# A change to a kernel

A Trainium2 kernel in Tile for eight cores. Each change is traced through the code before it is run; then its result is given, and at the end why.

## The inputs

From the reference program:

~~~python
kernel_name = 'mk_decoder_preln_d1_seqx_r4_aa304b'
~~~

The reference program's inputs, by name, type and shape, before any split over the cores:

~~~text
x: bfloat16 [16, 256, 512]
ctx_2048: bfloat16 [16, 256, 512]
L0_attn_qkv_w: bfloat16 [3072, 512]
L0_attn_qkv_b: bfloat16 [3072]
L0_attn_out_w: bfloat16 [512, 2048]
L0_attn_out_b: bfloat16 [512]
L0_attn_sinks: bfloat16 [32]
L0_xattn_ssm_kernel: bfloat16 [32, 512]
L0_xattn_D: bfloat16 [32]
L0_ffn_factors: bfloat16 [8, 512, 512]
L0_ffn_bias: bfloat16 [512]
~~~

## The kernel

This version passes the check below.

~~~python
import contextlib
import math
import ml_dtypes
import numpy as np
import concourse.bass as bass
import concourse.tile as tile
from concourse import mybir
BF = mybir.dt.bfloat16
F32 = mybir.dt.float32
ALU = mybir.AluOpType
ACTF = mybir.ActivationFunctionType
AX = mybir.AxisListType
EPS = 1e-5
HI, LO = 1e26, 1e-26
def input_shard_spec():
    c = ("core_a", "core_b", "hbm")
    return {
        "x": (c, None, None),
        "L0_attn_out_w": (None, c),
        "L0_ffn_factors": (None, None, c),
    }
def _rope_tables():
    HD, T = 64, 256
    freq = 150000.0 ** (np.arange(0, HD, 2, dtype=np.float32) / HD)
    conc = 0.1 * math.log(32.0) + 1.0
    d_half = HD // 2
    low = d_half * math.log(256 / (32.0 * 2 * math.pi)) / math.log(150000.0)
    high = d_half * math.log(256 / (1.0 * 2 * math.pi)) / math.log(150000.0)
    interp = 1.0 / (32.0 * freq)
    extrap = 1.0 / freq
    ramp = np.clip((np.arange(d_half, dtype=np.float32) - low) / (high - low), 0.0, 1.0)
    mask = 1.0 - ramp
    inv = interp * (1.0 - mask) + extrap * mask
    fr = np.outer(np.arange(T, dtype=np.float32), inv)
    cos = (np.cos(fr) * conc).astype(np.float32).T
    sin = (np.sin(fr) * conc).astype(np.float32).T
    cos = np.tile(cos, (4, 1))
    sin = np.tile(sin, (4, 1))
    return cos, sin
def _consts():
    ident = np.eye(128, dtype=np.float32)
    perm = np.zeros((128, 128), np.float32)
    for r in range(8):
        for h in range(2):
            for i in range(8):
                perm[r * 16 + h * 8 + i, i * 16 + h * 8 + r] = 1.0
    R = np.zeros((64, 64), np.float32)
    for f in range(32):
        R[f, 32 + f] = -1.0
        R[32 + f, f] = 1.0
    R2 = np.kron(np.eye(2, dtype=np.float32), R)
    rT = R2.T.copy()
    rr = R2.copy()
    cos, sin = _rope_tables()
    return np.concatenate([ident, perm, rT, rr, cos, sin, ident[::-1], perm.T], axis=1)
def kernel(tc, ins, outs):
    nc = tc.nc
    ins = {k: v[tuple(slice(None) for _ in v.shape)] for k, v in ins.items()}
    outs = [v[tuple(slice(None) for _ in v.shape)] for v in outs]
    x, ctx = ins["x"], ins["ctx_2048"]
    qkv_w, qkv_b = ins["L0_attn_qkv_w"], ins["L0_attn_qkv_b"]
    out_w, out_b = ins["L0_attn_out_w"], ins["L0_attn_out_b"]
    sinks, ssm, Dv = ins["L0_attn_sinks"], ins["L0_xattn_ssm_kernel"], ins["L0_xattn_D"]
    fac, fbias = ins["L0_ffn_factors"], ins["L0_ffn_bias"]
    out = outs[0]
    G8 = [list(range(8))]
    cst_np = _consts().astype(ml_dtypes.bfloat16)
    cst_dram = nc.inline_tensor(cst_np, name="cst")
    with contextlib.ExitStack() as es:
        P1 = es.enter_context(tc.tile_pool(name="p1", bufs=1))
        PS = es.enter_context(tc.tile_pool(name="ps_s", bufs=3, space=bass.MemoryType.PSUM))
        PA = es.enter_context(tc.tile_pool(name="ps_a", bufs=2, space=bass.MemoryType.PSUM))
        W2 = es.enter_context(tc.tile_pool(name="w2", bufs=2))
        W4 = es.enter_context(tc.tile_pool(name="w4", bufs=4))
        W6 = es.enter_context(tc.tile_pool(name="w6", bufs=6))
        W8 = es.enter_context(tc.tile_pool(name="w8", bufs=8))
        W1 = es.enter_context(tc.tile_pool(name="w1", bufs=1))
        DR = es.enter_context(tc.tile_pool(name="dr", bufs=1, space=bass.MemoryType.DRAM))
        K1 = tc.tile_pool(name="k1", bufs=1)
        K1c = K1.__enter__()
        def psum(shape, dt=F32, tag="ps"):
            return PA.tile(shape, dt, name="ps", tag=tag)
        def psum_s(shape, dt=F32):
            return PS.tile(shape, dt, name="pss", tag="S")
        def rev(a, n, w):
            return bass.AP(tensor=a.tensor, offset=a.offset + w - 1, ap=[list(a.ap[0]), [w, n], [-1, w]])
        cst = P1.tile([128, cst_np.shape[1]], BF, name="cst")
        nc.scalar.dma_start(out=cst[:, 0:256], in_=cst_dram[:, 0:256])
        w_sb = K1c.tile([128, 3, 512], BF, name="w_sb", tag="w_sb")
        pid = nc.scalar.partition_id()
        G_, e_ = pid // 2, pid % 2
        nc.scalar.dma_start(out=w_sb[:, 2, :], in_=qkv_w[bass.ds(G_ * 128 + e_ * 512 + 2048, 128), :])
        nc.scalar.dma_start(out=w_sb[:, 0, :], in_=qkv_w[bass.ds(G_ * 512 + e_ * 128, 128), :])
        nc.scalar.dma_start(out=w_sb[:, 1, :], in_=qkv_w[bass.ds(G_ * 512 + e_ * 128 + 256, 128), :])
        k_sb = K1c.tile([32, 512], BF, name="k_sb")
        nc.sync.dma_start(out=k_sb[:], in_=ssm[:, :])
        d_sb = K1c.tile([32, 1], BF, name="d_sb")
        nc.sync.dma_start(out=d_sb[:], in_=Dv.rearrange("(h o) -> h o", o=1))
        ps_ = nc.sync.partition_id()
        pg_ = nc.gpsimd.partition_id()
        ctx_sb = K1c.tile([128, 4, 512], BF, name="ctx_sb")
        for tt in range(4):
            src = ctx[:, bass.ds(pg_ * 16 + 128 * (tt % 2), 16), :].rearrange("(r b) p d -> b r p d", b=2)
            nc.gpsimd.dma_start(out=ctx_sb[:, tt, :], in_=src[tt // 2])
        x_sb = P1.tile([128, 4, 512], BF, name="x_sb")
        xf = x.rearrange("b (f p) d -> p (b f) d", p=128)
        nc.sync.dma_start(out=x_sb[:, 0:2, :], in_=xf[:, 0:2, :])
        kp = K1c.tile([32, 640], BF, name="kp")
        nc.vector.memset(kp[:, 512:640], 0.0)
        nc.vector.tensor_copy(out=kp[:, 0:512], in_=rev(k_sb[:], 1, 512))
        nc.vector.tensor_tensor(out=kp[:, 511:512], in0=k_sb[:, 0:1], in1=d_sb[:], op=ALU.add)
        kp_dram = DR.tile([32, 640], BF, name="kp_dram")
        nc.sync.dma_start(out=kp_dram[:, :], in_=kp[:])
        T = K1c.tile([128, 4, 512], BF, name="T")
        for z in range(2):
            kt = kp_dram[bass.ds(ps_ * 2 + 16 * z, 2), :]
            nc.sync.dma_start(
                out=T[:, 2 * z : 2 * z + 2, :],
                in_=bass.AP(tensor=kt.tensor, offset=kt.offset, ap=[[1, 128], [640, 2], [1, 512]]))
        nc.sync.dma_start(out=cst[:, 256:], in_=cst_dram[:, 256:])
        ident = cst[:, 0:128]
        perm = cst[:, 128:256]
        rT = cst[:, 256:384]
        rr = cst[:, 384:512]
        cos = cst[:, 512:768][:, None, :].broadcast_to([128, 2, 256])
        sin = cst[:, 768:1024][:, None, :].broadcast_to([128, 2, 256])
        anti = cst[:, 1024:1152]
        permT = cst[:, 1152:1280]
        b2d = K1c.tile([20, 128], BF, name="b2d")
        for s in range(2):
            nc.sync.dma_start(
                out=b2d[0:16, s * 64 : s * 64 + 64],
                in_=bass.AP(
                    tensor=qkv_b.tensor, offset=qkv_b.offset + s * 256, ap=[[512, 4], [64, 4], [1, 64]]
                ),
            )
        nc.sync.dma_start(
            out=b2d[16:20, :],
            in_=bass.AP(tensor=qkv_b.tensor, offset=qkv_b.offset + 2048, ap=[[128, 4], [1, 128]]),
        )
        def bcast_row(name, src, off, n, t_=None):
            if t_ is None:
                t_ = P1.tile([128, n], BF, name=name)
            nc.sync.dma_start(
                out=t_[:],
                in_=bass.AP(tensor=src.tensor, offset=src.offset + off, ap=[[0, 128], [1, n]]),
            )
            return t_
        vb = bcast_row("vb", qkv_b, 2560, 512)
        snk = bcast_row("snk", sinks, 0, 32)
        WC = [P1.tile([128, 8, 4, 128], BF, name=f"WC{i}", tag=f"big{i}") for i in range(3)]
        OWT = P1.tile([128, 8, 2, 512], BF, name="OWT")
        FA = P1.tile([128, 8, 4, 64], BF, name="FA")
        wt_my = [K1c.tile([128, 4, 128], BF, name=f"wt_my{i}") for i in range(3)]
        owt_my = K1c.tile([128, 2, 512], BF, name="owt_my")
        f_my = K1c.tile([128, 4, 64], BF, name="f_my")
        ps = psum_s([128, 4, 128], BF)
        for k in range(4):
            nc.tensor.transpose(ps[:, k, :], w_sb[:, 2, k * 128 : k * 128 + 128], ident)
        nc.scalar.copy(out=wt_my[2][:], in_=ps[:])
        for s in range(2):
            ps = psum_s([128, 4, 128], BF)
            for k in range(4):
                nc.tensor.transpose(ps[:, k, :], w_sb[:, s, k * 128 : k * 128 + 128], ident)
            for m in range(2):
                nc.vector.tensor_copy(
                    out=wt_my[m][:, :, s * 64 : s * 64 + 64], in_=ps[:, :, m * 64 : m * 64 + 64])
        ow_sb = K1c.tile([128, 4, 256], BF, name="ow_sb", tag="w_sb")
        f_sb = K1c.tile([128, 8, 4, 64], BF, name="f_sb")
        def send(cc, i, dst, src):
            return cc.remote_dma_broadcast_einops(
                dst[:], src[:], remote_sem=cc.sems[i], repeat="R p k c -> S p R k c")
        with tc.collective(
            replica_groups=G8, shared_outs=[w[:] for w in WC], sems=3
        ) as cc:
            for i, (dst, src) in enumerate(((WC[2], wt_my[2]), (WC[0], wt_my[0]), (WC[1], wt_my[1]))):
                cc.wait_inc(cc.sems[i], send(cc, i, dst, src), acquire=[dst[:]])
        ob = P1.tile([128, 512], BF, name="ob")
        fb = P1.tile([128, 512], BF, name="fb")
        def late_loads():
            gate = WC[1][:, 7, 0, 0:8]
            nc.gpsimd.tensor_copy(out=ow_sb[:, 0, 0:1], in_=gate[:, 0:1])
            nc.gpsimd.tensor_copy(out=f_sb[:, :, 0, 0], in_=gate[:, 0:8])
            nc.gpsimd.tensor_copy(out=ob[:, 0:1], in_=gate[:, 0:1])
            nc.gpsimd.tensor_copy(out=x_sb[:, 2, 0:1], in_=gate[:, 0:1])
            nc.sync.dma_start(out=x_sb[:, 2:4, :], in_=xf[:, 2:4, :])
            nc.gpsimd.tensor_copy(out=fb[:, 0:1], in_=gate[:, 0:1])
            nc.sync.dma_start(out=ow_sb[:], in_=out_w.rearrange("(t p) d -> p t d", p=128))
            bcast_row("ob", out_b, 0, 512, ob)
            for r in range(8):
                nc.sync.dma_start(out=f_sb[:, r], in_=fac[r].rearrange("(k p) e -> p k e", p=128))
            bcast_row("fb", fbias, 0, 512, fb)
        def late_weights():
            for t in range(4):
                nc.gpsimd.tensor_tensor(out=x_sb[:, t, :], in0=x_sb[:, t, :], in1=ob[:], op=ALU.add)
            for j in range(2):
                ps = psum([128, 4, 128], BF)
                for t in range(4):
                    nc.tensor.transpose(ps[:, t, :], ow_sb[:, t, j * 128 : j * 128 + 128], ident)
                nc.scalar.copy(out=owt_my[:, j, :], in_=ps[:].rearrange("p a b -> p (a b)"))
            psf = psum([128, 256])
            for r in range(8):
                nc.tensor.matmul(
                    psf[:], lhsT=ident, rhs=f_sb[:, r].rearrange("p a b -> p (a b)"),
                    start=(r == 0), stop=(r == 7),
                )
            nc.scalar.mul(out=f_my[:].rearrange("p a b -> p (a b)"), in_=psf[:], mul=1.0 / math.sqrt(8.0))
            with tc.collective(replica_groups=G8, shared_outs=[OWT[:], FA[:]], sems=2) as cc:
                for i, (dst, src) in enumerate(((OWT, owt_my), (FA, f_my))):
                    cc.wait_inc(cc.sems[i], send(cc, i, dst, src), acquire=[dst[:]])
        mhalf = P1.tile([128, 2], F32, name="mhalf")
        nc.vector.memset(mhalf[:], -0.5)
        epst = P1.tile([128, 1], F32, name="epst")
        nc.vector.memset(epst[:], EPS)
        def ln_stats(srcs, act=False):
            n = len(srcs)
            mv = W4.tile([128, 2, 2], F32, name="mv", tag="mv")
            for i, src in enumerate(srcs):
                st = W4.tile([128, 6], F32, name="st", tag="st")
                nc.vector.bn_stats(out=st[:], in_=src)
                nc.vector.bn_aggr(out=mv[:, i, :], in_=st[:])
            rs = W4.tile([128, 2], F32, name="rs", tag="rs")
            if act:
                nc.scalar.activation(out=rs[:, 0:n], in_=mv[:, 0:n, 1], func=ACTF.Sqrt, bias=epst[:, 0:1])
                nc.vector.reciprocal(out=rs[:, 0:n], in_=rs[:, 0:n])
                return mv, rs
            nc.gpsimd.tensor_scalar(
                out=rs[:, 0:n], in0=mv[:, 0:n, 1], scalar1=EPS, scalar2=None, op0=ALU.add)
            nc.gpsimd.tensor_tensor(out=rs[:, 0:n], in0=rs[:, 0:n], in1=mhalf[:, 0:n], op=ALU.pow)
            return mv, rs
        def ln_apply(dst, src, mv, rs, i):
            nc.vector.tensor_scalar(
                out=dst, in0=src, scalar1=mv[:, i, 0:1], scalar2=rs[:, i : i + 1],
                op0=ALU.subtract, op1=ALU.mult)
        xnT = P1.tile([128, 4, 512], BF, name="xnT")
        def ln1(b):
            mv, rs = ln_stats([x_sb[:, 2 * b, :], x_sb[:, 2 * b + 1, :]])
            for i in range(2):
                t = 2 * b + i
                xn = W2.tile([128, 512], BF, name="xn", tag="xn")
                ln_apply(xn[:], x_sb[:, t, :], mv, rs, i)
                ps = (psum_s if b == 0 else psum)([128, 4, 128], BF)
                for k in range(4):
                    nc.tensor.transpose(ps[:, k, :], xn[:, k * 128 : k * 128 + 128], ident)
                nc.vector.tensor_copy(out=xnT[:, :, t * 128 : t * 128 + 128], in_=ps[:])
        Y = P1.tile([128, 4, 4, 5, 128], BF, name="Y")
        def conv_in(tt):
            ps = (psum_s if tt == 0 else psum)([128, 4, 128], BF)
            for t in range(4):
                nc.tensor.transpose(ps[:, t, :], ctx_sb[:, tt, t * 128 : t * 128 + 128], perm)
            cT = W2.tile([128, 4, 192], BF, name="cT", tag="cT")
            nc.scalar.copy(out=cT[:, :, 0:128], in_=ps[:])
            nc.vector.tensor_copy(out=cT[:, :, 128:192], in_=ps[:, :, 0:64])
            kv = W2.tile([128, 4, 5, 128], BF, name="kv", tag="kv")
            c = cT[:]
            nc.vector.tensor_tensor(
                out=kv[:], in0=c[:, :, None, 0:128].broadcast_to([128, 4, 5, 128]),
                in1=bass.AP(tensor=c.tensor, offset=c.offset, ap=[list(c.ap[0]), [192, 4], [16, 5], [1, 128]]),
                op=ALU.mult)
            return kv
        def conv(tt, kv):
            z = tt % 2
            def one(u, h2):
                py = psum([128, 320])
                for t in range(u + 1):
                    dl = u - t
                    nc.tensor.matmul(
                        py[:].rearrange("p (c r) -> p c r", r=8),
                        lhsT=T[:, 2 * z + h2, 384 - dl * 128 : 512 - dl * 128],
                        rhs=kv[:, t].rearrange("p d (i h r) -> p h (d i) r", h=2, r=8)[:, h2],
                        start=(t == 0), stop=(t == u))
                nc.scalar.copy(
                    out=Y[:, tt, u].rearrange("p d (i h r) -> p h (d i) r", h=2, r=8)[:, h2],
                    in_=py[:].rearrange("p (c r) -> p c r", r=8))
            return [(lambda u=u, h2=h2: one(u, h2)) for u in range(4) for h2 in range(2)]
        bcol = P1.tile([128, 20], F32, name="bcol")
        esk = P1.tile([128, 32], F32, name="esk")
        def biases():
            psb = psum([128, 20], BF)
            nc.tensor.transpose(psb[:], b2d[:], ident[0:20, 0:20])
            nc.vector.tensor_copy(out=bcol[:], in_=psb[:])
        V = P1.tile([128, 4, 8, 65], BF, name="V")
        nc.vector.memset(V[:, :, :, 64:65], 1.0)
        KR = P1.tile([128, 4, 512], BF, name="KR")
        RK = P1.tile([128, 4, 512], BF, name="RK")
        def vproj(t):
            ps = psum([128, 512])
            for k in range(4):
                nc.tensor.matmul(
                    ps[:].rearrange("p (g c) -> p g c", g=4), lhsT=xnT[:, k, t * 128 : t * 128 + 128],
                    rhs=WC[2][:].rearrange("p (g e) k c -> p g e k c", e=2)[:, :, 1, k, :],
                    start=(k == 0), stop=(k == 3))
            nc.vector.tensor_tensor(
                out=V[:, t, :, 0:64], in0=ps[:].rearrange("p (g d) -> p g d", g=8),
                in1=vb[:].rearrange("p (g d) -> p g d", g=8), op=ALU.add)
        def proj2(b, tiles):
            ps = psum([128, 2, 256])
            for i, (wc, slot, _) in enumerate(tiles):
                for k in range(4):
                    nc.tensor.matmul(ps[:, i, :], lhsT=WC[wc][:, slot, k, :],
                                     rhs=xnT[:, k, b * 256 : b * 256 + 256],
                                     start=(k == 0), stop=(k == 3))
            raw = W4.tile([128, 2, 256], BF, name="raw", tag="raw")
            for i, (_, _, bi) in enumerate(tiles):
                nc.scalar.activation(
                    out=raw[:, i, :], in_=ps[:, i, :], func=ACTF.Identity, bias=bcol[:, bi : bi + 1])
            c = W8.tile([128, 2, 256], BF, name="c", tag="c")
            s = W8.tile([128, 2, 256], BF, name="s", tag="s")
            nc.vector.tensor_tensor(out=c[:], in0=raw[:], in1=cos, op=ALU.mult)
            nc.vector.tensor_tensor(out=s[:], in0=raw[:], in1=sin, op=ALU.mult)
            return c, s
        def kproj(b):
            kk = [proj2(b, [(2, 2 * g, 16 + g) for g in (2 * h, 2 * h + 1)]) for h in range(2)]
            yield
            for h in range(2):
                kc, ks = kk[h]
                for dst, w_, r_, a_ in ((KR, rT, ks, kc), (RK, rr, kc, ks)):
                    p1 = psum([128, 2, 256])
                    nc.tensor.matmul(p1[:].rearrange("p a b -> p (a b)"), lhsT=w_,
                                     rhs=r_[:].rearrange("p a b -> p (a b)"), start=True, stop=True)
                    nc.vector.tensor_tensor(
                        out=dst[:, 2 * h : 2 * h + 2, b * 256 : b * 256 + 256], in0=p1[:], in1=a_[:],
                        op=ALU.add)
        def qproj(b, g):
            return [proj2(b, [(i, 2 * g + m // 2, 4 * g + m) for m in (i, i + 2)]) for i in range(2)]
        DEN = [[P1.tile([128, 32], F32, name=f"den{b}{hq}") for hq in range(2)] for b in range(2)]
        AT = [P1.tile([128, 16, 2, 128], BF, name=f"AT{b}", tag=f"AT{b}") for b in range(2)]
        def causal(v, n):
            nc.gpsimd.affine_select(
                out=v, in_=v, pattern=[[0, 2], [0, n], [1, 128]],
                compare_op=ALU.is_ge, fill=0.0, base=0, channel_multiplier=-1)
        def window(v):
            nc.gpsimd.affine_select(
                out=v, in_=v, pattern=[[0, 2], [0, 2], [-1, 128]],
                compare_op=ALU.is_gt, fill=0.0, base=0, channel_multiplier=1)
        def score_tile(b, g, parts):
            S = PS.tile([128, 2, 512], F32, name="S", tag="S")
            for j, ((qc, qs), r, hq) in enumerate(parts):
                for s in range(2):
                    pr = slice(s * 64, s * 64 + 64)
                    kk = slice(b * 256 + r * 128, b * 256 + r * 128 + 128)
                    qq = slice(hq * 128, hq * 128 + 128)
                    o = S[:, s, j * 256 : j * 256 + 256].rearrange("p (m q) -> p m q", m=2)
                    nc.tensor.matmul(o, lhsT=KR[pr, g, kk], rhs=qc[pr, :, qq], start=True, stop=False)
                    nc.tensor.matmul(o, lhsT=RK[pr, g, kk], rhs=qs[pr, :, qq], start=False, stop=True)
            pt = W6.tile([128, 2, 2, 2, 128], BF, name="pt", tag="pt")
            nc.scalar.activation(
                out=pt[:].rearrange("p s j m q -> p s (j m q)"), in_=S[:], func=ACTF.Exp, scale=0.125)
            return pt
        def scores0(b, g, Q):
            pt = score_tile(b, g, [(Q[0], 0, 0), (Q[1], 0, 0)])
            causal(pt[:].rearrange("p s i m q -> p s (i m) q"), 4)
            return pt
        def scores1(b, g, Q, i):
            pt = score_tile(b, g, [(Q[i], 0, 1), (Q[i], 1, 1)])
            window(pt[:, :, 0])
            causal(pt[:, :, 1], 2)
            return pt
        def pv(b, g, hq, PT):
            A = W2.tile([128, 512], BF, name="A", tag="A")
            O = PS.tile([128, 2, 512], F32, name="O", tag="S")
            Ov = O[:, :, 0:260].rearrange("p s (m d) -> p s m d", d=65)
            for s in range(2):
                for m in range(4):
                    for r in range(hq + 1):
                        lhsT = PT[m % 2][:, s, r, m // 2, :] if hq else PT[0][:, s, m % 2, m // 2, :]
                        nc.tensor.matmul(
                            Ov[:, s, m, :], lhsT=lhsT, rhs=V[:, b * 2 + r, 2 * g + s, :],
                            start=(r == 0), stop=(r == hq))
            den = DEN[b][hq][:, 8 * g : 8 * g + 8].rearrange("p (s m) -> p s m", s=2)
            nc.vector.tensor_tensor(
                out=den, in0=Ov[:, :, :, 64],
                in1=esk[:, 8 * g : 8 * g + 8].rearrange("p (s m) -> p s m", s=2), op=ALU.add)
            rec = W4.tile([128, 2, 4], F32, name="rec", tag="rec")
            nc.vector.reciprocal(out=rec[:], in_=den)
            nc.vector.tensor_tensor(
                out=A[:].rearrange("p (s m d) -> p s m d", s=2, m=4),
                in0=Ov[:, :, :, 0:64], in1=rec[:, :, :, None].broadcast_to([128, 2, 4, 64]), op=ALU.mult)
            return A
        def at(b, g, hq, A, pp=psum):
            ps = pp([128, 4, 128], BF)
            for c in range(4):
                nc.tensor.transpose(ps[:, c, :], A[:, c * 128 : c * 128 + 128], ident)
            (nc.scalar.copy if hq else nc.vector.tensor_copy)(
                out=AT[b][:, 4 * g : 4 * g + 4, hq, :], in_=ps[:])
        xr = [P1.tile([128, 512], BF, name=f"xr{t}") for t in range(4)]
        def outproj(b, z):
            last = b and z
            po = (psum_s if last else psum)([128, 512])
            x2 = W2.tile([128, 512], BF, name="x2", tag="x2")
            def mm(c):
                nc.tensor.matmul(po[:], lhsT=AT[b][:, c, z, :], rhs=OWT[:, c // 2, c % 2, :],
                                 start=(c == 0), stop=(c == 15))
            def add():
                nc.vector.tensor_tensor(out=x2[:], in0=po[:], in1=x_sb[:, 2 * b + z, :], op=ALU.add)
            def redo():
                for c in range(16):
                    mm(c)
                add()
            for c in range(16):
                mm(c)
                if c % 4 == 3 and c < 15 and (c == 11 or not last):
                    yield redo
            add()
            if last:
                yield redo
            r_ = xr[b * 2 + z]
            with tc.collective(replica_groups=G8, shared_outs=[r_[:]], sems=1) as cc:
                inc = cc.remote_dma_broadcast_einops(
                    r_[:], x2[:], remote_sem=cc.sems[0], rearrange="R (S p) f -> S (R p) f")
                cc.wait_inc(cc.sems[0], inc, acquire=[r_[:]])
        ov = out.rearrange("(r b) (z s p) d -> b z s r p d", b=2, s=8, z=2)
        def tl(shape, name, t):
            return (W1 if t == 3 else W2).tile(shape, BF, name=name, tag={"xn": "lg", "qT": "fA"}.get(name, name + "3") if t == 3 else name)
        def p2l(t):
            xin = xr[t][:]
            xn = tl([128, 512], "xn", t)
            mv, rs = ln_stats([xin], t >= 2)
            ln_apply(rev(xn[:], 4, 128), xin.rearrange("p (u l) -> p u l", u=4), mv, rs, 0)
            return xin, xn
        def p2a(t, xin, xn):
            pp = psum_s if t == 3 else psum
            ps = pp([128, 4, 128], BF)
            for u in range(4):
                nc.tensor.transpose(ps[:, u, :], xn[:, u * 128 : u * 128 + 128], perm)
            qT = tl([128, 4, 192], "qT", t)
            nc.scalar.copy(out=qT[:, :, 0:128], in_=ps[:])
            nc.scalar.copy(out=qT[:, :, 128:192], in_=ps[:, :, 0:64])
            pr = (P1 if t == 3 else hold["L1"]).tile([128, 8, 4, 128], BF, name="pr", tag="big2" if t == 3 else "pr")
            q_ = qT[:]
            nc.vector.tensor_tensor(
                out=pr[:, 0:5].rearrange("p e u c -> p u e c"), in0=Y[:, t],
                in1=bass.AP(tensor=q_.tensor, offset=q_.offset, ap=[list(q_.ap[0]), [192, 4], [16, 5], [1, 128]]),
                op=ALU.mult)
            for d in range(1, 4):
                e, n = 8 - d, 16 * d
                nc.vector.tensor_tensor(
                    out=pr[:, e, :, n:128], in0=Y[:, t, :, d, 0 : 128 - n], in1=qT[:, :, 0 : 128 - n],
                    op=ALU.mult)
                nc.vector.tensor_tensor(
                    out=pr[:, e, :, 0:n], in0=Y[:, t, :, d, 128 - n : 128], in1=qT[:, :, 128 - n : 128],
                    op=ALU.mult)
            if t < 2:
                nc.vector.tensor_tensor(out=pr[:, 0:4], in0=pr[:, 0:4], in1=pr[:, 4:8], op=ALU.add)
            return xin, pr
        def p2m(t, xin, pr):
            pp = psum_s if t == 3 else psum
            px = pp([128, 512])
            nc.tensor.matmul(px[:], lhsT=perm, rhs=xin, start=True, stop=False)
            ne = 4 if t < 2 else 8
            for e in range(ne):
                for u in range(4):
                    nc.tensor.matmul(
                        px[:, u * 128 : u * 128 + 128], lhsT=pr[:, e, u, :], rhs=anti,
                        start=False, stop=(u == 3 and e == ne - 1))
            x3 = tl([128, 512], "x3", t)
            nc.scalar.copy(out=x3[:], in_=px[:])
            xn = tl([128, 512], "xn", t)
            mv, rs = ln_stats([x3[:]], t >= 1)
            ln_apply(xn[:], x3[:], mv, rs, 0)
            return xn, x3
        def p2b(t, xn, x3):
            pp = psum_s if t == 3 else psum
            ps = pp([128, 4, 128], BF)
            for k in range(4):
                nc.tensor.transpose(ps[:, k, :], xn[:, k * 128 : k * 128 + 128], permT)
            xT = tl([128, 4, 128], "xT", t)
            nc.scalar.copy(out=xT[:], in_=ps[:])
            pf = pp([128, 512])
            nc.tensor.matmul(pf[:], lhsT=permT, rhs=x3[:], start=True, stop=False)
            for k in range(4):
                nc.tensor.matmul(pf[:].rearrange("p (r e) -> p r e", r=8), lhsT=xT[:, k, :],
                                 rhs=FA[:, :, k, :], start=False, stop=(k == 3))
            y = tl([128, 512], "y", t)
            nc.vector.tensor_tensor(out=y[:], in0=pf[:], in1=fb[:], op=ALU.add)
            gat = (P1 if t in (1, 2) else hold["L2"]).tile([128, 8, 512], BF, name=f"gat{t}", tag=("gat", "AT0", "big1", "gat")[t])
            with tc.collective(replica_groups=G8, shared_outs=[gat[:]], sems=1) as cc:
                inc = cc.remote_dma_broadcast_einops(
                    gat[:], y[:], remote_sem=cc.sems[0], repeat="R p f -> S p R f")
                cc.wait_inc(cc.sems[0], inc, acquire=[gat[:]])
            for sl in range(8):
                eng = nc.sync if (sl % 2 or t < 2) else nc.scalar
                eng.dma_start(out=ov[t // 2, t % 2, sl], in_=gat[:, sl, :])
        ones = P1.tile([128, 1], BF, name="ones")
        nc.vector.memset(ones[:], 1.0)
        def flag(b, hqs):
            mx = W1.tile([128, 2], F32, name="mx", tag="mx")
            d = DEN[b][hqs[0]][:]
            if len(hqs) > 1:
                dd = W1.tile([128, 2, 32], F32, name="dd", tag="dd")
                for i, op in enumerate((ALU.max, ALU.min)):
                    nc.vector.tensor_tensor(out=dd[:, i, :], in0=d, in1=DEN[b][1][:], op=op)
                    nc.vector.tensor_reduce(out=mx[:, i : i + 1], in_=dd[:, i, :], axis=AX.X, op=op)
            else:
                nc.vector.tensor_reduce(out=mx[:, 0:1], in_=d, axis=AX.X, op=ALU.max)
                nc.vector.tensor_reduce(out=mx[:, 1:2], in_=d, axis=AX.X, op=ALU.min)
            ok = W1.tile([128, 2], F32, name="ok", tag="ok")
            nc.vector.tensor_scalar(out=ok[:, 0:1], in0=mx[:, 0:1], scalar1=HI, scalar2=None, op0=ALU.is_le)
            nc.vector.tensor_scalar(out=ok[:, 1:2], in0=mx[:, 1:2], scalar1=LO, scalar2=None, op0=ALU.is_ge)
            bad = W1.tile([128, 1], BF, name="bad", tag="bad")
            nc.vector.scalar_tensor_tensor(
                out=bad[:], in0=ok[:, 0:1], scalar=ok[:, 1:2], in1=ones[:], op0=ALU.mult, op1=ALU.not_equal)
            pb = psum([1, 1])
            nc.tensor.matmul(pb[:], lhsT=bad[:], rhs=ones[:], start=True, stop=True)
            fl = P1.tile([1, 1], mybir.dt.int32, name=f"fl{b}{hqs[0]}")
            nc.vector.tensor_copy(out=fl[:], in_=pb[:])
            return fl
        def safe_attention(b, hqs, g):
            def dyn(t, mul, add=0):
                return t[:, bass.ds(g * mul + add, 1)]
            Q = []
            for m in range(4):
                ps = psum([128, 256])
                for k in range(4):
                    nc.tensor.matmul(
                        ps[:], lhsT=dyn(WC[m % 2][:], 2, m // 2)[:, 0, k, :],
                        rhs=xnT[:, k, b * 256 : b * 256 + 256], start=(k == 0), stop=(k == 3))
                raw = W1.tile([128, 256], BF, name="fraw", tag="fraw")
                nc.vector.tensor_tensor(
                    out=raw[:], in0=ps[:], in1=dyn(bcol[:], 4, m).broadcast_to([128, 256]), op=ALU.add)
                q = W4.tile([128, 2, 256], BF, name="fq", tag="fq")
                nc.vector.tensor_tensor(out=q[:, 0], in0=raw[:], in1=cos[:, 0], op=ALU.mult)
                nc.vector.tensor_tensor(out=q[:, 1], in0=raw[:], in1=sin[:, 0], op=ALU.mult)
                Q.append(q)
            krg = W1.tile([128, 256], BF, name="krg", tag="krg")
            rkg = W1.tile([128, 256], BF, name="rkg", tag="rkg")
            nc.vector.tensor_copy(out=krg[:], in_=dyn(KR[:], 1)[:, 0, b * 256 : b * 256 + 256])
            nc.vector.tensor_copy(out=rkg[:], in_=dyn(RK[:], 1)[:, 0, b * 256 : b * 256 + 256])
            sk = W1.tile([128, 8], F32, name="sk", tag="sk")
            nc.vector.tensor_copy(out=sk[:], in_=snk[:, bass.ds(g * 8, 8)])
            A = W1.tile([128, 2, 512], BF, name="fA", tag="fA")
            for s in range(2):
                pr = slice(s * 64, s * 64 + 64)
                vg = W1.tile([128, 2, 64], BF, name="vg", tag="vg")
                for k in range(2):
                    nc.vector.tensor_copy(out=vg[:, k, :], in_=dyn(V[:, b * 2 + k], 2, s)[:, 0, 0:64])
                for m in range(4):
                    for hq in hqs:
                        nk = 128 * (hq + 1)
                        qq = slice(hq * 128, hq * 128 + 128)
                        sp = psum([128, 256])
                        nc.tensor.matmul(sp[:, 0:nk], lhsT=Q[m][pr, 0, qq], rhs=krg[pr, 0:nk],
                                         start=True, stop=False)
                        nc.tensor.matmul(sp[:, 0:nk], lhsT=Q[m][pr, 1, qq], rhs=rkg[pr, 0:nk],
                                         start=False, stop=True)
                        lg = W1.tile([128, 256], F32, name="lg", tag="lg")
                        nc.scalar.activation(out=lg[:, 0:nk], in_=sp[:, 0:nk], func=ACTF.Copy, scale=0.125)
                        nc.gpsimd.affine_select(
                            out=lg[:, nk - 128 : nk], in_=lg[:, nk - 128 : nk], pattern=[[-1, 128]],
                            compare_op=ALU.is_ge, fill=-3e38, base=0, channel_multiplier=1)
                        if hq:
                            nc.gpsimd.affine_select(
                                out=lg[:, 0:128], in_=lg[:, 0:128], pattern=[[1, 128]],
                                compare_op=ALU.is_gt, fill=-3e38, base=0, channel_multiplier=-1)
                        nm = W1.tile([128, 1], F32, name="nm", tag="nm")
                        nc.vector.tensor_reduce(out=nm[:], in_=lg[:, 0:nk], axis=AX.X, op=ALU.max, negate=True)
                        nc.scalar.activation(out=lg[:, 0:nk], in_=lg[:, 0:nk], func=ACTF.Exp, bias=nm[:, 0:1])
                        dn = W1.tile([128, 2], F32, name="dn", tag="dn")
                        nc.vector.tensor_reduce(out=dn[:, 0:1], in_=lg[:, 0:nk], axis=AX.X, op=ALU.add)
                        nc.scalar.activation(
                            out=dn[:, 1:2], in_=sk[:, 4 * s + m : 4 * s + m + 1], func=ACTF.Exp, bias=nm[:, 0:1])
                        rc = W1.tile([128, 1], F32, name="rc", tag="rc")
                        nc.vector.tensor_tensor(out=rc[:], in0=dn[:, 0:1], in1=dn[:, 1:2], op=ALU.add)
                        nc.vector.reciprocal(out=rc[:], in_=rc[:])
                        eb = W1.tile([128, 256], BF, name="eb", tag="eb")
                        nc.vector.tensor_scalar(
                            out=eb[:, 0:nk], in0=lg[:, 0:nk], scalar1=rc[:, 0:1], scalar2=None, op0=ALU.mult)
                        tp = psum([128, 2, 128], BF)
                        for k in range(hq + 1):
                            nc.tensor.transpose(tp[:, k, :], eb[:, k * 128 : k * 128 + 128], ident)
                        et = W1.tile([128, 2, 128], BF, name="et", tag="et")
                        nc.vector.tensor_copy(out=et[:, 0 : hq + 1, :], in_=tp[:, 0 : hq + 1, :])
                        o = psum([128, 64])
                        for k in range(hq + 1):
                            nc.tensor.matmul(o[:], lhsT=et[:, k, :], rhs=vg[:, k, :],
                                             start=(k == 0), stop=(k == hq))
                        nc.vector.tensor_copy(
                            out=A[:, hq, s * 256 + m * 64 : s * 256 + m * 64 + 64], in_=o[:])
            for hq in hqs:
                for c in range(4):
                    ps = psum([128, 128], BF)
                    nc.tensor.transpose(ps[:], A[:, hq, c * 128 : c * 128 + 128], ident)
                    nc.vector.tensor_copy(out=dyn(AT[b][:], 4, c)[:, 0, hq, :], in_=ps[:])
        ENG = [mybir.EngineType.PE, mybir.EngineType.Activation, mybir.EngineType.DVE, mybir.EngineType.Pool, mybir.EngineType.SP]
        def guard(b, hqs, fl, redo=None):
            rv = nc.values_load(fl[0:1, 0:1], engines=ENG, min_val=0, max_val=128)
            with tc.If(rv != 0):
                with tc.For_i(0, 4) as g:
                    safe_attention(b, hqs, g)
                if redo:
                    redo()
        def run(gen):
            for _ in gen:
                pass
        kv = {0: conv_in(0)}
        biases()
        ln1(0)
        for f in conv(0, kv[0]):
            f()
        kv[1] = conv_in(1)
        vproj(0)
        vproj(1)
        kp0 = kproj(0)
        next(kp0)
        late_loads()
        nc.scalar.activation(out=esk[:], in_=snk[:], func=ACTF.Exp)
        Q = {(0, 0): qproj(0, 0)}
        run(kp0)
        order = [(b, g) for b in range(2) for g in range(4)]
        hold = {}
        def set_kv(t):
            kv[t] = conv_in(t)
        def kp1():
            hold["k1"] = kproj(1)
            next(hold["k1"])
        def close_early():
            K1.__exit__(None, None, None)
            hold["L1"] = es.enter_context(tc.tile_pool(name="l1", bufs=1, reuse_waits="tile"))
            hold["L2"] = es.enter_context(tc.tile_pool(name="l2", bufs=1, reuse_waits="tile"))
        def late_conv(t):
            return [(lambda i=i: conv(t, kv[t])[i]()) for i in range(8)]
        def P2L(t):
            return lambda: hold.__setitem__(("l", t), p2l(t))
        def P2A(t):
            return lambda: hold.__setitem__(("a", t), p2a(t, *hold["l", t]))
        def P2M(t):
            return lambda: hold.__setitem__(("m", t), p2m(t, *hold["a", t]))
        def P2B(t):
            return lambda: p2b(t, *hold["m", t])
        fill0 = (
            [lambda: set_kv(2)] + late_conv(1) + [lambda: ln1(1)] + [lambda: set_kv(3)] + late_conv(2)
            + [lambda: vproj(2), lambda: vproj(3), kp1, lambda: run(hold["k1"])]
            + late_conv(3) + [late_weights, close_early]
        )
        items = [(0, g, k) for g in range(4) for k in range(3)]
        items += [(1, g, 0) for g in range(4)] + [(1, g, k) for g in range(4) for k in (1, 2)]
        tasks = []
        def pull(k):
            for _ in range(k):
                while tasks:
                    try:
                        next(tasks[0])
                        break
                    except StopIteration:
                        tasks.pop(0)
        extra = {
            12: [lambda: hold.__setitem__("f0", flag(0, (0, 1)))],
            13: [lambda: guard(0, (0, 1), hold["f0"]), lambda: tasks.extend([outproj(0, 0), outproj(0, 1)])],
            16: [lambda: hold.__setitem__("f1", flag(1, (0,)))],
            17: [lambda: guard(1, (0,), hold["f1"]), lambda: tasks.append(outproj(1, 0))],
            18: [P2L(0)],
            20: [P2A(0)],
            21: [P2L(1)],
            22: [P2M(0)],
        }
        PT, todo_pv, todo_at = {}, [], []
        nf = 0
        for n, (b, g, k) in enumerate(items):
            PT[b, g, k] = scores0(b, g, Q[b, g]) if k == 0 else scores1(b, g, Q[b, g], k - 1)
            if k == 0:
                j = order.index((b, g)) + 1
                if j < 8:
                    Q[order[j]] = qproj(*order[j])
            for a in todo_at:
                at(*a, pp=psum_s if n > 14 else psum)
            todo_at = []
            for bb, gg, hq in todo_pv:
                pts = [PT[bb, gg, 1], PT[bb, gg, 2]] if hq else [PT[bb, gg, 0]]
                todo_at.append((bb, gg, hq, pv(bb, gg, hq, pts)))
            todo_pv = [(b, g, 0)] if k == 0 else [(b, g, 1)] if k == 2 else []
            for f in fill0[nf : nf + 3]:
                f()
            nf += 3
            for f in extra.get(n, []):
                f()
            pull(3 if 13 <= n < 19 else 2)
        pull(16)
        for a in todo_at:
            at(*a)
        o11 = outproj(1, 1)
        redo = next(o11)
        for bb, gg, hq in todo_pv:
            A = pv(bb, gg, hq, [PT[bb, gg, 1], PT[bb, gg, 2]])
            fl = flag(1, (1,))
            at(bb, gg, hq, A)
        next(o11)
        guard(1, (1,), fl, redo)
        run(o11)
        P2A(1)()
        P2B(0)()
        P2M(1)()
        P2L(2)()
        P2A(2)()
        P2B(1)()
        P2L(3)()
        P2M(2)()
        P2A(3)()
        P2B(2)()
        P2M(3)()
        P2B(3)()
~~~

## The check

Each version is built for the chip and then run in the instruction-level simulator with its race detector on. The run must end, and the outputs must be finite and agree with the reference within bounds. A version can fail by a data race, a semaphore race, a deadlock, NaN or inf, wrong values, a read of memory that it has not written, or a refusal by the build. The simulator fills memory that was never written with NaN and refuses most reads of bytes that still belong to an earlier tile. Tile gives a tile its slot at its first write; tiles of one tag take their slots in the order in which the code first writes them, while other ready work may be reordered; a deadlock over slots is found when the kernel is built.

## Change 1, to the kernel above

~~~diff
--- before.py
+++ after.py
@@ -5,6 +5,7 @@
 import concourse.bass as bass
 import concourse.tile as tile
 from concourse import mybir
+from concourse.replica_groups import get_cc_xor_peer_info
 BF = mybir.dt.bfloat16
 F32 = mybir.dt.float32
 ALU = mybir.AluOpType
@@ -98,6 +99,7 @@
         nc.sync.dma_start(out=d_sb[:], in_=Dv.rearrange("(h o) -> h o", o=1))
         ps_ = nc.sync.partition_id()
         pg_ = nc.gpsimd.partition_id()
+        pall = nc.partition_id()
         ctx_sb = K1c.tile([128, 4, 512], BF, name="ctx_sb")
         for tt in range(4):
             src = ctx[:, bass.ds(pg_ * 16 + 128 * (tt % 2), 16), :].rearrange("(r b) p d -> b r p d", b=2)
@@ -415,7 +417,7 @@
         def p2l(t):
             xin = xr[t][:]
             xn = tl([128, 512], "xn", t)
-            mv, rs = ln_stats([xin], t >= 2)
+            mv, rs = ln_stats([xin], t >= 3)
             ln_apply(rev(xn[:], 4, 128), xin.rearrange("p (u l) -> p u l", u=4), mv, rs, 0)
             return xin, xn
         def p2a(t, xin, xn):
@@ -468,19 +470,31 @@
             nc.scalar.copy(out=xT[:], in_=ps[:])
             pf = pp([128, 512])
             nc.tensor.matmul(pf[:], lhsT=permT, rhs=x3[:], start=True, stop=False)
+            nc.tensor.matmul(pf[:], lhsT=onesr[:], rhs=fb[0:1, :], start=False, stop=False)
             for k in range(4):
                 nc.tensor.matmul(pf[:].rearrange("p (r e) -> p r e", r=8), lhsT=xT[:, k, :],
                                  rhs=FA[:, :, k, :], start=False, stop=(k == 3))
-            y = tl([128, 512], "y", t)
-            nc.vector.tensor_tensor(out=y[:], in0=pf[:], in1=fb[:], op=ALU.add)
-            gat = (P1 if t in (1, 2) else hold["L2"]).tile([128, 8, 512], BF, name=f"gat{t}", tag=("gat", "AT0", "big1", "gat")[t])
-            with tc.collective(replica_groups=G8, shared_outs=[gat[:]], sems=1) as cc:
-                inc = cc.remote_dma_broadcast_einops(
-                    gat[:], y[:], remote_sem=cc.sems[0], repeat="R p f -> S p R f")
-                cc.wait_inc(cc.sems[0], inc, acquire=[gat[:]])
-            for sl in range(8):
-                eng = nc.sync if (sl % 2 or t < 2) else nc.scalar
-                eng.dma_start(out=ov[t // 2, t % 2, sl], in_=gat[:, sl, :])
+            y = hold["L2"].tile([128, 512], BF, name=f"y{t}")
+            nc.scalar.copy(out=y[:], in_=pf[:])
+            return y
+        def gather(t, y):
+            cc, gat = hold["cc"], hold["gat"][t]
+            for arm in tc.SwitchCoreId([mybir.EngineType.Pool], n=128):
+                r = arm.logical % 8
+                chip = arm.logical - r
+                to0 = [get_cc_xor_peer_info(chip + i, i, node_id_4=arm.node_id_4) for i in range(8)]
+                cc.remote_dma(
+                    gat[:, r, :], y[:], remote_sem=cc.sems[t], pid=to0[r].peer_pid,
+                    routing_id=to0[r].peer_routing_id, dma_engine_mask=to0[r].peer_dma_mask)
+                if r == 0:
+                    cc.wait_inc(
+                        cc.sems[t], sum(p.peer_dma_mask.bit_count() for p in to0), acquire=[gat[:]])
+            with tc.If((ps_ if t < 3 else pall) == 0):
+                for sl in range(8):
+                    eng = nc.scalar if t == 3 and sl % 2 == 0 else nc.sync
+                    eng.dma_start(out=ov[t // 2, t % 2, sl], in_=gat[:, sl, :])
+        onesr = P1.tile([1, 128], BF, name="onesr")
+        nc.vector.memset(onesr[:], 1.0)
         ones = P1.tile([128, 1], BF, name="ones")
         nc.vector.memset(ones[:], 1.0)
         def flag(b, hqs):
@@ -626,7 +640,7 @@
         def P2M(t):
             return lambda: hold.__setitem__(("m", t), p2m(t, *hold["a", t]))
         def P2B(t):
-            return lambda: p2b(t, *hold["m", t])
+            return lambda: hold.__setitem__(("b", t), p2b(t, *hold["m", t]))
         fill0 = (
             [lambda: set_kv(2)] + late_conv(1) + [lambda: ln1(1)] + [lambda: set_kv(3)] + late_conv(2)
             + [lambda: vproj(2), lambda: vproj(3), kp1, lambda: run(hold["k1"])]
@@ -649,9 +663,11 @@
             16: [lambda: hold.__setitem__("f1", flag(1, (0,)))],
             17: [lambda: guard(1, (0,), hold["f1"]), lambda: tasks.append(outproj(1, 0))],
             18: [P2L(0)],
+            19: [P2L(1)],
             20: [P2A(0)],
-            21: [P2L(1)],
+            21: [P2L(2)],
             22: [P2M(0)],
+            23: [P2A(1)],
         }
         PT, todo_pv, todo_at = {}, [], []
         nf = 0
@@ -686,15 +702,20 @@
         next(o11)
         guard(1, (1,), fl, redo)
         run(o11)
-        P2A(1)()
         P2B(0)()
+        P2A(2)()
         P2M(1)()
-        P2L(2)()
-        P2A(2)()
+        P2L(3)()
+        P2A(3)()
         P2B(1)()
-        P2L(3)()
         P2M(2)()
-        P2A(3)()
+        P2M(3)()
         P2B(2)()
-        P2M(3)()
         P2B(3)()
+        hold["gat"] = [
+            (P1 if t else hold["L2"]).tile([128, 8, 512], BF, name=f"gat{t}", tag=("gat", "AT0", "big1", "big0")[t])
+            for t in range(4)
+        ]
+        with tc.collective(replica_groups=G8, shared_outs=[g_[:] for g_ in hold["gat"]], sems=4) as hold["cc"]:
+            for t in range(4):
+                gather(t, hold["b", t])
~~~

### Trace

1. The hunks in order.
- Import of `get_cc_xor_peer_info`.
- `pall = nc.partition_id()`: a core id for every engine.
- `p2l`: the Sqrt path only for t = 3, so t = 2 takes the Pool `pow` path.
- `p2b`: the bias enters as a K=1 matmul from `onesr` and `fb[0:1, :]` into bank `pf`. `y` moves to L2 as `y0..y3`, written by a ScalarE copy, and is returned.
- `gather`: `remote_dma` to one core, one semaphore per t, a wait only where r is 0, and stores under `tc.If`.
- `onesr` [1,128] in P1.
- `P2B` stores its result in `hold`.
- `extra`: P2L(1) at 19, P2L(2) at 21, P2A(1) at 23.
- Tail reordered; four `gat` tiles (L2, and P1 tags AT0, big1, big0); one collective with `sems=4`.

2. Is `xr[2]` written before P2L(2) at n=21? `outproj` for a pair that is not last yields at c = 3, 7, 11. At n=13, three pulls take the three yields of (0,0). At n=14 the first pull finishes (0,0) and steps (0,1); two more exhaust its yields. At n=15 (0,1) finishes, so `xr[1]` exists before P2L(1) at 19. At n=17 `outproj(1, 0)` is appended and `pull(3)` takes its yields; at n=18 `pull(3)` finishes it, with its collective and `acquire=[r_[:]]`. P2L(2) is three items later. P2L(3) follows `run(o11)`. Closed.

3. Tag "xn" in W2 has two slots. First writes in code order: a = P2L(0), b = P2L(1), c = P2L(2), d = P2M(0), e = P2M(1), f = P2M(2). c needs a free, and a is read by P2A(0) at 20. d needs b or c free. b is read by P2A(1) at 23, after d in the code. Is that a cycle? P2A(1)'s transposes need b and one "ps" bank. The px bank of P2M(0) is released by its `x3` copy, before d. So b can be read while d's `ln_apply` waits, and Tile may move that ready work forward. No edge leads from those transposes back to d. e needs a further slot: d is read by P2B(0), c by P2A(2)'s transposes, both earlier. f needs one of d and e. No cycle.

4. Tag "pr" in L1 has one slot. P2A(1) writes pr1 at n=23 after P2M(0)'s matmuls read pr0. The tail has P2A(2) before P2M(1), so pr2's first write waits for P2M(1) to read pr1. Does P2M(1) need anything behind pr2? Its px needs a "ps" bank; P2A(2)'s own `ps` is freed by the two ScalarE copies into `qT`, whose slot (qT0) was freed by P2A(0). Its `x3` slot is free, and its e slot comes from step 3, at P2A(2)'s transposes. None depends on the multiplies into pr2. P2M(1) goes ahead and frees the slot. pr3 is in "big2", the old `WC[2]`, whose readers `vproj` and `kproj` are long past; `safe_attention` uses only `WC[m % 2]`. Closed.

5. The t = 3 tags in W1: "lg" holds P2L(3)'s xn, read by P2A(3), then P2M(3)'s xn, in that order. `qT` is in "fA" after the last guard. `mv`, `rs`, `st` have four slots. P2L(0..2) and P2M(0) make four, and those of P2L(0) and P2L(1) end at a and b. Closed.

6. PSUM and the bias. `pf` opens with `start=True` over all 512 columns and 128 partitions, so the bits are set across the bank; the K=1 matmul with `start=False` adds 1.0 × fb on every row. The Trainium skill's PSUM page states that a matmul without `first_mm` accumulates where the bit is set. lhsT [1,128] and rhs [1,512] both start at partition 0 and are bf16, and the output fits one bank. `onesr` is memset before any call of `p2b`, and `fb` is loaded by `late_loads`. The copy out is ScalarE from PSUM to SBUF, a legal read. The value equals the former add.

7. Space. L2 grows from one 8 KiB `gat` to 8 KiB plus four 1 KiB y tiles, 12 KiB; with L1's 8 KiB that is 20 KiB. The closed K1 held 3072+1024+4096+1280+4096+256+3072+2048+512+4096 bytes, about 23 KiB, so the pair fits that region. "y" leaves W2 and W1, freeing 3 KiB, against 256 bytes for `onesr`. Distinct names without tags already give separate tiles (`xr0..3`), so four live y tiles do not share a slot.

8. The `gat` slots. AT0 was last read by `outproj(0, *)`. big1 and big0 are `WC[1]` and `WC[0]`, last read by the final guard's `safe_attention`. All are 8 KiB. Remote writers could land in a slot in use on core 0; the collective lists every one in `shared_outs`, which is how earlier collectives took `xr` and `gat`. Closed as far as printed.

9. The send. For r = 5, `get_cc_xor_peer_info(chip + 5, 5)` names the peer chip+5 xor 5 = chip+0, provided chip is a multiple of 8, which `arm.logical - r` makes. So every core sends to core 0, in slot `gat[:, r, :]`, one distinct slot each. That matches the old layout "S p R f" and `ov[..., sl]` with sl = source. Core 0 sends to itself with xor 0 and counts its own mask.

10. The wait. On core 0 it is the sum of `peer_dma_mask.bit_count()` over the eight senders. The Trainium skill's DMA page says each participating engine posts +1 after its data, so the full sum means every slot has landed. Each t has its own semaphore, so t = 1 arrivals cannot fill t = 0's count. No partial wait is used. Whether `remote_dma` increments exactly one per mask bit is not printed.

11. Could Pool's wait stall something? On core 0 Pool waits for sems[0] before issuing the t = 1 self-send. Other cores' t = 0 sends depend on no later work of core 0 beyond the collective's readiness, and all LN work on Pool is emitted earlier. No cycle.

12. The stores. t < 3 uses `ps_`, a sync value, and only `nc.sync` issues; t = 3 also uses `nc.scalar`, and the condition is `pall`, which covers both. Reads of `gat` come after `acquire=[gat[:]]`. On cores 1 to 7 `gat` is unwritten, but the branch is not taken, so nothing reads it.

13. Output on cores 1 to 7. Formerly every core stored all eight `sl` slices; now only core 0 does. If each core's copy of the output is compared, seven hold never-written NaN. If only core 0's or a shared tensor is compared, all is written: four (t//2, t%2) pairs times eight slices. The lines deciding which are not printed. No output shard is declared.

14. Weighing. No ordering, slot, space or value fault follows from the printed lines. The riskiest new access is the read of `gat` on core 0, closed by `cc.wait_inc(... sum(p.peer_dma_mask.bit_count() ...), acquire=[gat[:]])`. Two doubts stay open: the treatment of the other cores' outputs, which would show as NaN, and the builder's view of the switch and one-engine `If`. The forecast is that it passes, with the unwritten outputs as the leading alternative.

Verdict before the run: it passes the check (chance of passing: 66 in 100).

### Result

The version passed the check.

## Why change 1 passed

A near version read memory that it had not written, or went out of bounds:

~~~text
concourse.bass_interp.WorkerFailure: Worker process crashed during simulation: 5 (exit code 1), 7 (exit code 1)
Worker 5 raised RuntimeError: Attempt to read data for sbuf tensor gat0_3036 (id: 461) accessed memory that's potentially conflicting with
- ctx_sb_139 (line 102, id: 10)
- kp_146 (line 109, id: 12)
(The other workers' errors are in this exception's `raised`, and on stderr.)
~~~

From that version to this one (the hunks that bear on the fault; 3 others are left out):

~~~diff
--- before.py
+++ after.py
@@ -100,4 +100,5 @@
         ps_ = nc.sync.partition_id()
         pg_ = nc.gpsimd.partition_id()
+        pall = nc.partition_id()
         ctx_sb = K1c.tile([128, 4, 512], BF, name="ctx_sb")
         for tt in range(4):
@@ -470,24 +471,29 @@
             pf = pp([128, 512])
             nc.tensor.matmul(pf[:], lhsT=permT, rhs=x3[:], start=True, stop=False)
+            nc.tensor.matmul(pf[:], lhsT=onesr[:], rhs=fb[0:1, :], start=False, stop=False)
             for k in range(4):
                 nc.tensor.matmul(pf[:].rearrange("p (r e) -> p r e", r=8), lhsT=xT[:, k, :],
                                  rhs=FA[:, :, k, :], start=False, stop=(k == 3))
-            y = tl([128, 512], "y", t)
-            nc.vector.tensor_tensor(out=y[:], in0=pf[:], in1=fb[:], op=ALU.add)
-            gat = (P1 if t in (1, 2) else hold["L2"]).tile([128, 8, 512], BF, name=f"gat{t}", tag=("gat", "AT0", "big1", "gat")[t])
-            with tc.collective(replica_groups=G8, shared_outs=[gat[:]], sems=1) as cc:
-                for arm in tc.SwitchCoreId([mybir.EngineType.Pool], n=128):
-                    r = arm.logical % 8
-                    chip = arm.logical - r
-                    to0 = [get_cc_xor_peer_info(chip + i, i, node_id_4=arm.node_id_4) for i in range(8)]
-                    cc.remote_dma(
-                        gat[:, r, :], y[:], remote_sem=cc.sems[0], pid=to0[r].peer_pid,
-                        routing_id=to0[r].peer_routing_id, dma_engine_mask=to0[r].peer_dma_mask)
-                    if r == 0:
-                        cc.wait_inc(
-                            cc.sems[0], sum(p.peer_dma_mask.bit_count() for p in to0), acquire=[gat[:]])
-            for sl in range(8):
-                eng = nc.sync if (sl % 2 or t < 2) else nc.scalar
-                eng.dma_start(out=ov[t // 2, t % 2, sl], in_=gat[:, sl, :])
+            y = hold["L2"].tile([128, 512], BF, name=f"y{t}")
+            nc.scalar.copy(out=y[:], in_=pf[:])
+            return y
+        def gather(t, y):
+            cc, gat = hold["cc"], hold["gat"][t]
+            for arm in tc.SwitchCoreId([mybir.EngineType.Pool], n=128):
+                r = arm.logical % 8
+                chip = arm.logical - r
+                to0 = [get_cc_xor_peer_info(chip + i, i, node_id_4=arm.node_id_4) for i in range(8)]
+                cc.remote_dma(
+                    gat[:, r, :], y[:], remote_sem=cc.sems[t], pid=to0[r].peer_pid,
+                    routing_id=to0[r].peer_routing_id, dma_engine_mask=to0[r].peer_dma_mask)
+                if r == 0:
+                    cc.wait_inc(
+                        cc.sems[t], sum(p.peer_dma_mask.bit_count() for p in to0), acquire=[gat[:]])
+            with tc.If((ps_ if t < 3 else pall) == 0):
+                for sl in range(8):
+                    eng = nc.scalar if t == 3 and sl % 2 == 0 else nc.sync
+                    eng.dma_start(out=ov[t // 2, t % 2, sl], in_=gat[:, sl, :])
+        onesr = P1.tile([1, 128], BF, name="onesr")
+        nc.vector.memset(onesr[:], 1.0)
         ones = P1.tile([128, 1], BF, name="ones")
         nc.vector.memset(ones[:], 1.0)
~~~

The change sends every core's `y` to core 0 only: each arm uses `to0[r]`, and only the arm with `r == 0` declares a count with `acquire=[gat[:]]`. On the other seven cores no printed write reaches `gat`, so the easiest break is a store that still reads it there.

The line that prevents it is `with tc.If((ps_ if t < 3 else pall) == 0):` around the eight `eng.dma_start` reads. For t < 3 only `nc.sync` issues, so the sync value `ps_` is enough. At t = 3 `nc.scalar` issues as well, hence `pall = nc.partition_id()`.

The near version already had the same one-destination send, but ran the `for sl in range(8)` stores on every core. Workers 5 and 7 crashed, and worker 5's message names a read of `gat0` on bytes of `ctx_sb` and `kp`: tiles of the closed `K1` pool whose space `L2` reuses. The message names the tile, and in the near version those stores are the only printed reads of `gat`. The deciding rule comes from the task's check, and the message shows it: most reads of bytes still belonging to an earlier tile are refused, this DMA's read of `gat0` among them.

On core 0 the stores wait for the count over all eight senders. By default a `wait_inc` executes nothing itself; it orders later accesses to `gat`. Each t has its own semaphore and its own tile.

On a chip. No chip run of this version is shown, and a pass in the simulator leaves that open.

The trace in hindsight. The forecast was right. Step 12 decided it: "the branch is not taken, so nothing reads it".

Step 11 is false: "On core 0 Pool waits for sems[0] before issuing the t = 1 self-send". By default `cc.wait_inc` only declares a count and holds no engine, inside a switch arm too; later accesses to `gat` wait. Its conclusion, no cycle, stands.

Step 13's doubt is settled: the check accepts stores from core 0 alone. Step 10 left open whether each mask bit gives one increment; the run ended with correct values, so the declared count was met in the simulator. Step 8 leaned on how earlier collectives used `shared_outs`, not on a printed rule.

To carry over. When a broadcast to all cores becomes a send to one core, check that every later read of the destination runs only on that core, on each engine that issues one; the arm holding the count protects no read elsewhere.
